# A change to a kernel

A Trainium2 kernel in Tile for eight cores. Each change is traced through the code before it is run; then its result is given, and at the end why.

## The reference

~~~python
import numpy as np
import jax
import jax.numpy as jnp
def _softmax(x, axis=-1):
    return jax.nn.softmax(x, axis=axis)
def _gelu(x):
    return jax.nn.gelu(x, approximate=True)
def _silu(x):
    return jax.nn.silu(x)
def _sigmoid(x):
    return jax.nn.sigmoid(x)
def _layernorm(x, axis=-1, eps=1e-5):
    m = jnp.mean(x, axis=axis, keepdims=True)
    v = jnp.var(x, axis=axis, keepdims=True)
    return (x - m) / jnp.sqrt(v + eps)
def _scatter_add(tgt, idx, src, axis=0):
    return tgt.at[idx].add(src)
def _segment_sum(src, seg, n):
    return jax.ops.segment_sum(src, seg, n)
kernel_name = 'mk_conv_seq_d1_conv_nhwc256_79adce'
def setup_float32(seed: int = 0):
    np.random.seed(seed)
    _w = jnp.asarray
    def _rec_inputs():
        import jax
        import jax.numpy as jnp
        _gk = jax.random.key(0)
        x = -0.0002928 + 1 * jax.random.normal(jax.random.fold_in(_gk, 1), (4, 64, 64, 256), jnp.float32)
        return x
    x = _rec_inputs()
    def _L0_conv_setup():
        import jax, jax.numpy as jnp
        import numpy as np
        key = jax.random.key(0)
        ks = jax.random.split(key, 8)
        B, W, H, C = (4, 64, 64, 256)
        C2 = C // 2
        s = 0.05
        x = jax.random.normal(ks[0], (B, W, H, C), dtype=jnp.float32)
        Wq = jax.random.normal(ks[1], (C, C2), dtype=jnp.float32) * s
        bq = jax.random.normal(ks[2], (C2,), dtype=jnp.float32) * s
        Wk = jax.random.normal(ks[3], (C, C2), dtype=jnp.float32) * s
        bk = jax.random.normal(ks[4], (C2,), dtype=jnp.float32) * s
        Wv = jax.random.normal(ks[5], (C, C), dtype=jnp.float32) * s
        bv = jax.random.normal(ks[6], (C,), dtype=jnp.float32) * s
        gamma = jnp.array([0.5], dtype=jnp.float32)
        return {'x': x, 'Wq': Wq, 'bq': bq, 'Wk': Wk, 'bk': bk, 'Wv': Wv, 'bv': bv, 'gamma': gamma}
    _L0_conv_all = _L0_conv_setup()
    _L0_conv_in = {k: v for k, v in _L0_conv_all.items() if k in ('Wq', 'bq', 'Wk', 'bk', 'Wv', 'bv', 'gamma', )}
    del _L0_conv_all
    return {
        "x": x,
        "L0_conv_Wq": _L0_conv_in["Wq"],
        "L0_conv_bq": _L0_conv_in["bq"],
        "L0_conv_Wk": _L0_conv_in["Wk"],
        "L0_conv_bk": _L0_conv_in["bk"],
        "L0_conv_Wv": _L0_conv_in["Wv"],
        "L0_conv_bv": _L0_conv_in["bv"],
        "L0_conv_gamma": _L0_conv_in["gamma"],
    }
def reference_float32(x, L0_conv_Wq, L0_conv_bq, L0_conv_Wk, L0_conv_bk, L0_conv_Wv, L0_conv_bv, L0_conv_gamma):
    import jax
    import jax.numpy as jnp
    def _L0_conv_ref(x, Wq, bq, Wk, bk, Wv, bv, gamma):
        import jax, jax.numpy as jnp
        import numpy as np
        B, W, H, C = x.shape
        N = W * H
        q = jnp.einsum('bwhc,cd->bwhd', x, Wq) + bq
        k = jnp.einsum('bwhc,cd->bwhd', x, Wk) + bk
        v = jnp.einsum('bwhc,cd->bwhd', x, Wv) + bv
        pq = q.reshape(B, -1, N)
        pk = k.reshape(B, -1, N)
        pv = v.reshape(B, -1, N)
        energy = jnp.einsum('bcn,bcm->bnm', pq, pk)
        attention = jax.nn.softmax(energy, axis=-1)
        out = jnp.einsum('bcm,bnm->bcn', pv, attention)
        out = out.reshape(B, W, H, C)
        return gamma * out + x
    def _gn(v, G=32, eps=1e-5):
        B_, H_, W_, C_ = v.shape
        g = v.reshape(B_, H_, W_, G, C_ // G)
        m = jnp.mean(g, axis=(1, 2, 4), keepdims=True)
        s = jnp.var(g, axis=(1, 2, 4), keepdims=True)
        return ((g - m) / jnp.sqrt(s + eps)).reshape(v.shape)
    def _ln_c(v, eps=1e-6):
        m = jnp.mean(v, axis=-1, keepdims=True)
        s = jnp.var(v, axis=-1, keepdims=True)
        return (v - m) / jnp.sqrt(s + eps)
    def _ln_t(v, eps=1e-5):
        m = jnp.mean(v, axis=-1, keepdims=True)
        s = jnp.var(v, axis=-1, keepdims=True)
        return (v - m) / jnp.sqrt(s + eps)
    def _to_tokens(v):
        B_, H_, W_, C_ = v.shape
        return v.reshape(B_, H_ * W_, C_)
    def _from_tokens(t, like):
        return t.reshape(like.shape)
    x = _L0_conv_ref(x, L0_conv_Wq, L0_conv_bq, L0_conv_Wk, L0_conv_bk, L0_conv_Wv, L0_conv_bv, L0_conv_gamma)
    return x
def setup_inputs():
    return {k: jnp.asarray(v).astype(jnp.bfloat16) for k, v in setup_float32(0).items()}
def reference(**inputs):
    out = reference_float32(**{k: v.astype(jnp.float32) for k, v in inputs.items()})
    return jax.tree.map(lambda v: v.astype(jnp.bfloat16), out)
~~~

## The kernel

This version passes the check below.

~~~python
from concourse import bass, masks, mybir
from concourse import replica_groups as RG
from concourse.libnrt import PhysicalAddress
F32 = mybir.dt.float32
I32 = mybir.dt.int32
BF16 = mybir.dt.bfloat16
ACTF = mybir.ActivationFunctionType
ALU = mybir.AluOpType
AX = mybir.AxisListType
ET = mybir.EngineType
CHUNKS = [(0, 512), (512, 512), (1024, 512), (1536, 256), (1792, 256)]
NP = 14
R_MAX = 2.0**80
R_MIN = 2.0**-60
def input_shard_spec():
    return {"x": (("core_a", "core_b"), None, None, None)}
def _peer(arm, r):
    base = arm.logical - arm.logical % 8
    me = RG.logical_to_physical_core_id(arm.logical, arm.node_id_4)
    to = RG.logical_to_physical_core_id(base + r, arm.node_id_4)
    pa = PhysicalAddress.from_phys(to)
    mask = RG.get_dma_mask_from_physical(me, to)
    return dict(pid=pa.pnc, routing_id=arm.pa.rid, dma_engine_mask=mask)
def _n_engines(arm, src, dst):
    base = arm.logical - arm.logical % 8
    a = RG.logical_to_physical_core_id(base + src, arm.node_id_4)
    b = RG.logical_to_physical_core_id(base + dst, arm.node_id_4)
    return bin(RG.get_dma_mask_from_physical(a, b)).count("1")
def kernel(tc, ins, outs):
    nc = tc.nc
    x, out = ins["x"], outs[0]
    xf = x[:, :, :, :].flatten()
    nch = len(CHUNKS)
    h_v = nc.vector.partition_id() % 2
    h_a = nc.scalar.partition_id() % 2
    with (
        tc.sbuf_pool(name="const", bufs=1) as cp,
        tc.sbuf_pool(name="work", bufs=1) as wp,
        tc.psum_pool(name="ps", bufs=2) as pp,
    ):
        ones = cp.tile([128, 512], BF16, name="ones")
        nc.vector.memset(ones[:], 1.0)
        one1 = cp.tile([1, 1], F32, name="one1")
        nc.vector.memset(one1[:], 1.0)
        ident = cp.tile([128, 128], BF16, name="ident")
        masks.make_identity(nc, ident[:])
        xl = cp.tile([128, 2, 8, 256], BF16, name="xl")
        xsrc = xf.rearrange("(c g k j e) -> c g k j e", c=128, g=2, k=2, j=8)
        xr = cp.tile([128, 2, 2, 1024], BF16, name="xr")
        xrsrc = xf.rearrange("(c g a k e) -> c g a k e", c=128, g=2, a=2, k=2)
        wqk = cp.tile([128, 2, 256], BF16, name="wqk")
        wv = cp.tile([128, 2, 256], BF16, name="wv")
        bqk = cp.tile([128, 256], BF16, name="bqk")
        bvt = cp.tile([128, 2], BF16, name="bvt")
        gam = cp.tile([128, 1], BF16, name="gam")
        bvf = cp.tile([128, 2], F32, name="bvf")
        gamf = cp.tile([128, 1], F32, name="gamf")
        for arm in tc.SwitchCoreId([ET.SP], n=128):
            k = arm.logical % 2
            for g in range(2):
                for q in range(2):
                    nc.sync.dma_start(
                        out=xl[:, g, 4 * q : 4 * q + 4, :], in_=xsrc[:, g, k, 4 * q : 4 * q + 4, :]
                    )
            nc.sync.dma_start(out=wv[:], in_=ins["L0_conv_Wv"][:, :].rearrange("(k p) d -> p k d", p=128))
        nc.scalar.dma_start(out=wqk[:, :, 0:128], in_=ins["L0_conv_Wq"][:, :].rearrange("(k p) d -> p k d", p=128))
        nc.scalar.dma_start(out=wqk[:, :, 128:256], in_=ins["L0_conv_Wk"][:, :].rearrange("(k p) d -> p k d", p=128))
        nc.scalar.dma_start(out=bqk[:, 128:256], in_=ins["L0_conv_bk"][:].partition_broadcast(128))
        nc.gpsimd.dma_start(out=bqk[:, 0:128], in_=ins["L0_conv_bq"][:].partition_broadcast(128))
        nc.gpsimd.dma_start(
            out=bvt[:], in_=ins["L0_conv_bv"][:].rearrange("(k p) -> p k", p=128), allow_slow_non_contiguous=True
        )
        nc.gpsimd.dma_start(out=gam[:], in_=ins["L0_conv_gamma"][:].partition_broadcast(128))
        tl = cp.tile([1, 1], F32, name="tl")
        nc.scalar.activation(out=tl[:], in_=one1[:], func=ACTF.Exp)
        xT = cp.tile([128, 2, 2, 8, 128], BF16, name="xT")
        Q = cp.tile([128, 16, 128], BF16, name="Q")
        Ks = cp.tile([128, 128], BF16, name="Ks")
        Kall = cp.tile([128, 2, 2, 8, 128], BF16, name="Kall")
        Vq = [cp.tile([128, 2, 4, 2, 256], BF16, name=f"V{q}") for q in range(2)]
        units = [(ci, 0, 2) for ci in range(nch - 1)] + [(nch - 1, 0, 1), (nch - 1, 1, 1)]
        recv = [cp.tile([128, 8, gn, CHUNKS[ci][1]], BF16, name=f"recv{i}") for i, (ci, _, gn) in enumerate(units)]
        Kt = Kall[:, :, :, :, :].rearrange("c g h j d -> c (g h j) d")
        lim = cp.tile([128, 2, nch], F32, name="lim")
        flag = cp.tile([128, 16], BF16, name="flag")
        fall = cp.tile([128, 8, 16], BF16, name="fall")
        fint = cp.tile([128, 1], I32, name="fint")
        def vt(rho):
            h, j, e = rho // 16, rho % 16 // 2, rho % 2
            return Vq[j // 4][:, h, j % 4, e, :]
        Qf = Q[:].rearrange("c j d -> c (j d)")
        ov = ovs = out[:, :, :, :].rearrange("b w h c -> b (w h c)").rearrange(
            "b (c g a k n) -> c b k g a n", c=128, g=2, a=2, k=2
        )
        with tc.collective(
            replica_groups=[list(range(8))],
            shared_outs=[Kall[:], Vq[0][:], Vq[1][:], fall[:]] + [t[:] for t in recv],
            sems=5 + len(units),
        ) as cc, tc.manual_schedule(engines={ET.PE, ET.DVE, ET.Activation}):
            def ps_e(shape, dt=F32):
                return pp.tile(shape, dt, name="e", tag="e", bufs=2)
            def ps_a(shape, dt=F32):
                return pp.tile(shape, dt, name="a", tag="a", bufs=2)
            warm = ps_a([128, 512])
            for i in range(8):
                nc.tensor.matmul(warm[:], lhsT=ones[:, 0:128], rhs=ones[:], start=True, stop=True)
            def tr(q, g):
                first = q == 0 and g == 0
                ps = (ps_e if first else ps_a)([128, 2, 4, 128], BF16)
                for k in range(2):
                    for j in range(4):
                        nc.tensor.transpose(
                            out=ps[:, k, j, :], in_=xl[:, g, 4 * q + j, k * 128 : (k + 1) * 128], identity=ident[:]
                        )
                dst = xT[:, :, g, 4 * q : 4 * q + 4, :]
                if first:
                    nc.vector.tensor_copy(out=dst, in_=ps[:])
                else:
                    nc.scalar.copy(out=dst, in_=ps[:])
            bb = bqk[:].rearrange("c (a d) -> c a d", a=2)
            def proj(ps, g, js, c0, c1):
                for i, j in enumerate(js):
                    for k in range(2):
                        nc.tensor.matmul(
                            ps[:, i, :],
                            lhsT=xT[:, k, g, j, :],
                            rhs=wqk[:, k, c0:c1],
                            start=k == 0,
                            stop=k == 1,
                        )
            def kput(ps, g, j0, nj):
                nc.vector.tensor_tensor(
                    out=Kall[:, g, bass.ds(h_v, 1), j0 : j0 + nj, :].rearrange("c o j d -> c (o j) d"),
                    in0=ps,
                    in1=bb[:, 1:2, :].to_broadcast([128, nj, 128]),
                    op=ALU.add,
                )
            def qput(ps, g, q):
                i0 = g * 8 + 4 * q
                nc.vector.tensor_tensor(
                    out=Q[:, i0 : i0 + 4, :], in0=ps, in1=bb[:, 0:1, :].to_broadcast([128, 4, 128]), op=ALU.add
                )
            def qproj(g, q):
                ps = ps_a([128, 4, 128])
                proj(ps, g, range(4 * q, 4 * q + 4), 0, 128)
                qput(ps[:], g, q)
            def vproj(jp, e, dve=False):
                ps = ps_a([128, 2, 256])
                for jj in range(2):
                    for k in range(2):
                        nc.tensor.matmul(
                            ps[:, jj, :],
                            lhsT=wv[:, k, e * 128 : (e + 1) * 128],
                            rhs=xT[:, k, :, 2 * jp + jj, :],
                            start=k == 0,
                            stop=k == 1,
                        )
                jl = 2 * jp % 4
                dst = Vq[jp // 2][:, bass.ds(h_v if dve else h_a, 1), jl : jl + 2, e, :].rearrange(
                    "p o j c -> p (o j) c"
                )
                if dve:
                    nc.vector.tensor_scalar(
                        out=dst, in0=ps[:], scalar1=bvf[:, e : e + 1], scalar2=None, op0=ALU.add
                    )
                else:
                    nc.scalar.activation(out=dst, in_=ps[:], func=ACTF.Identity, bias=bvt[:, e : e + 1])
            def send_k(g):
                for arm in tc.SwitchCoreId([ET.Pool], n=128):
                    r = arm.logical % 8
                    cc.remote_dma(Kall[:, g, r % 2], Kall[:, g, r % 2], remote_sem=cc.sems[g], **_peer(arm, r ^ 1))
                    cc.wait_inc(cc.sems[g], _n_engines(arm, r ^ 1, r), acquire=[Kall[:, g, 1 - r % 2]])
            def send_v(q):
                for arm in tc.SwitchCoreId([ET.Pool], n=128):
                    r = arm.logical % 8
                    v = Vq[q]
                    cc.remote_dma(v[:, r % 2], v[:, r % 2], remote_sem=cc.sems[2 + q], **_peer(arm, r ^ 1))
                    if q:
                        for a in range(2):
                            nc.gpsimd.dma_start(out=xr[:, :, a, :], in_=xrsrc[:, :, a, r % 2, :])
                    cc.wait_inc(cc.sems[2 + q], _n_engines(arm, r ^ 1, r), acquire=[v[:, 1 - r % 2]])
            mx = wp.tile([128, 1], BF16, name="mx")
            m1 = wp.tile([1, 1], BF16, name="m1")
            nshift = cp.tile([128, 1], F32, name="nshift")
            tr(0, 0)
            tr(1, 0)
            ps = ps_e([128, 4, 256])
            proj(ps, 0, range(4), 0, 256)
            qput(ps[:, :, 0:128], 0, 0)
            nc.vector.tensor_tensor(out=Ks[:], in0=ps[:, 0, 128:256], in1=bb[:, 1, :], op=ALU.add)
            kput(ps[:, :, 128:256], 0, 0, 4)
            tr(0, 1)
            ps = ps_e([128, 4, 128])
            proj(ps, 0, range(4, 8), 128, 256)
            kput(ps[:], 0, 4, 4)
            send_k(0)
            tr(1, 1)
            pse = ps_a([128, 512])
            nc.tensor.matmul(pse[:], lhsT=Ks[:], rhs=Qf[:, 0:512], start=True, stop=True)
            nc.vector.reduce_max(out=mx[:], in_=pse[:], axis=AX.X)
            ps = ps_e([128, 8, 128])
            proj(ps[:, 0:4, :], 1, range(4), 128, 256)
            vproj(0, 0)
            proj(ps[:, 4:8, :], 1, range(4, 8), 128, 256)
            psm = ps_a([1, 128], BF16)
            nc.tensor.transpose(out=psm[:], in_=mx[:], identity=ident[:])
            nc.vector.reduce_max(out=m1[:], in_=psm[:], axis=AX.X)
            vproj(0, 1)
            psb = ps_a([128, 1])
            nc.tensor.matmul(psb[:], lhsT=ones[0:1, 0:128], rhs=m1[:], start=True, stop=True)
            nc.vector.tensor_scalar(out=nshift[:], in0=psb[:], scalar1=-1.0, scalar2=None, op0=ALU.mult)
            kput(ps[:], 1, 0, 8)
            send_k(1)
            nc.vector.tensor_copy(out=bvf[:], in_=bvt[:])
            nc.vector.tensor_copy(out=gamf[:], in_=gam[:])
            fill = [
                lambda: vproj(1, 0),
                lambda: (vproj(1, 1, True), send_v(0)),
                lambda: vproj(2, 0, True),
                lambda: vproj(2, 1, True),
                lambda: vproj(3, 0, True),
                lambda: (vproj(3, 1, True), send_v(1)),
                lambda: qproj(0, 1),
                lambda: qproj(1, 0),
                lambda: qproj(1, 1),
            ]
            steps = []
            for ci, (n0, w) in enumerate(CHUNKS):
                T = 1024 // w
                for t in range(0, 32, T):
                    steps.append((ci, n0, w, T, t))
            P, acc, acs, pair, rinv = {}, {}, {}, {}, {}
            sfin = {}
            todo = []
            def emit_e(i):
                ci, n0, w, T, t = steps[i]
                ps = ps_e([128, T, w])
                for u in range(T):
                    nc.tensor.matmul(ps[:, u, :], lhsT=Kt[:, t + u, :], rhs=Qf[:, n0 : n0 + w], start=True, stop=True)
                p = wp.tile([128, T, w], BF16, name="p", tag="p", bufs=NP)
                nc.scalar.activation(out=p[:], in_=ps[:], func=ACTF.Exp, bias=nshift[:, 0:1], scale=1.0)
                P[i] = p
                if t // T % 2:
                    todo.append((i + (4 if i < 12 else 0), i))
            def emit_adds(i):
                ci, n0, w, T, t = steps[i]
                j = t // T
                p = P[i]
                pr = wp.tile([128, T, w], BF16, name="pr", tag="pr", bufs=2)
                nc.vector.tensor_tensor(out=pr[:], in0=P[i - 1][:], in1=p[:], op=ALU.add)
                if j == 1:
                    pair[ci] = pr
                    return
                if j == 3:
                    acs[ci] = wp.tile([128, T, w], F32, name="acs", tag="acs", bufs=2)
                src = pair[ci] if j == 3 else acs[ci]
                nc.vector.tensor_tensor(out=acs[ci][:], in0=src[:], in1=pr[:], op=ALU.add)
                if t + T == 32:
                    cur, m = acs[ci], T
                    while m > 1:
                        m //= 2
                        nxt = wp.tile([128, m, w], BF16 if m == 1 else F32, name="fold", tag=f"fold{m}", bufs=2)
                        nc.vector.tensor_tensor(out=nxt[:], in0=cur[:, 0:m, :], in1=cur[:, m : 2 * m, :], op=ALU.add)
                        cur = nxt
                    sfin[i + 4] = (ci, cur, w)
            def emit_sum(ci, sb, w):
                ps = ps_e([128, w])
                nc.tensor.matmul(ps[:], lhsT=ones[:, 0:128], rhs=sb[:, 0, :], start=True, stop=True)
                s = wp.tile([128, w], F32, name="s", tag="s", bufs=2)
                nc.scalar.copy(out=s[:], in_=ps[:])
                r = wp.tile([128, w], F32, name="rinv", tag="rinv", bufs=2)
                nc.vector.reciprocal(out=r[:], in_=s[:])
                rinv[ci] = r
                nc.vector.tensor_reduce(out=lim[:, 0, ci : ci + 1], in_=r[:], axis=AX.X, op=ALU.max)
                nc.vector.tensor_reduce(out=lim[:, 1, ci : ci + 1], in_=r[:], axis=AX.X, op=ALU.min)
                if ci == nch - 1:
                    send_flag()
            def send_flag():
                ok = wp.tile([128, 2, nch], F32, name="ok")
                nc.vector.tensor_scalar(out=ok[:, 0, :], in0=lim[:, 0, :], scalar1=R_MAX, scalar2=None, op0=ALU.is_le)
                nc.vector.tensor_scalar(out=ok[:, 1, :], in0=lim[:, 1, :], scalar1=R_MIN, scalar2=None, op0=ALU.is_ge)
                okm = wp.tile([128, 1], F32, name="okm")
                nc.vector.tensor_reduce(out=okm[:], in_=ok[:], axis=AX.XY, op=ALU.min)
                nc.vector.tensor_scalar(
                    out=flag[:], in0=okm[:].to_broadcast([128, 16]), scalar1=0.5, scalar2=None, op0=ALU.is_lt
                )
                sem = cc.sems[4 + len(units)]
                cc.remote_dma_broadcast_einops(fall[:], flag[:], remote_sem=sem, repeat="R p f -> S p R f")
                cc.wait_inc(sem, 16, acquire=[fall[:]])
            def finish_unit(ui):
                ci, g0, gn = units[ui]
                n0, w = CHUNKS[ci]
                rc = recv[ui]
                o = wp.tile([128, gn, w], F32, name="o", tag="o", bufs=2)
                nc.vector.scalar_tensor_tensor(
                    out=o[:], in0=acc[ci, g0][:, g0 : g0 + gn, 0:w], scalar=gam[:, 0:1],
                    in1=rinv[ci][:].unsqueeze(1).to_broadcast([128, gn, w]),
                    op0=ALU.mult, op1=ALU.mult,
                )
                a0, nn = n0 // 1024, n0 % 1024
                nc.vector.tensor_tensor(
                    out=rc[:, 0], in0=o[:], in1=xr[:, g0 : g0 + gn, a0, nn : nn + w], op=ALU.add
                )
                final = ui == len(units) - 1
                for arm in tc.SwitchCoreId([ET.Pool, ET.SP] + ([ET.Activation] if final else []), n=128):
                    r = arm.logical % 8
                    if r != 0:
                        cc.remote_dma(rc[:, r], rc[:, 0], remote_sem=cc.sems[4 + ui], **_peer(arm, 0))
                    else:
                        cc.wait_inc(
                            cc.sems[4 + ui],
                            sum(_n_engines(arm, s, 0) for s in range(1, 8)),
                            acquire=[rc[:, 1:8]],
                        )
                        for g in range(gn):
                            for k in range(2):
                                eng = nc.scalar if final and k else nc.sync
                                eng.dma_start(
                                    out=ov[:, :, k, g0 + g, a0, nn : nn + w],
                                    in_=rc[:, :, g, :].rearrange("c (b k) n -> c b k n", k=2)[:, :, k, :],
                                )
            def av_mm(i, g):
                ci, n0, w, T, t = steps[i]
                for u in range(T):
                    nc.tensor.matmul(
                        acc[ci, g][:, g, 0:w],
                        lhsT=vt(t + u)[:, g * 128 : (g + 1) * 128],
                        rhs=P[i][:, u, :],
                        start=(t + u == 0),
                        stop=(t + u == 31),
                    )
            av = []
            for i, (ci, n0, w, T, t) in enumerate(steps):
                if ci < nch - 1:
                    av.append((i, (0, 1), ci if t + T == 32 else None))
            last = [i for i, s in enumerate(steps) if s[0] == nch - 1]
            for g in range(2):
                for i in last:
                    av.append((i, (g,), nch - 1 + g if i == last[-1] else None))
            def emit_av(a):
                i, gs, ui = av[a]
                ci, t = steps[i][0], steps[i][4]
                if t == 0 and gs[0] == 0:
                    acc[ci, 0] = acc[ci, 1] = ps_a([128, 2, 512])
                if t == 0 and gs[0] == 1:
                    acc[ci, 1] = ps_a([128, 2, 512])
                for g in gs:
                    av_mm(i, g)
                if ui is not None:
                    finish_unit(ui)
            n = len(steps)
            a = 0
            for i in range(n):
                emit_e(i)
                if i in sfin:
                    emit_sum(*sfin.pop(i))
                if i < len(fill):
                    fill[i]()
                while todo and todo[0][0] <= i:
                    emit_adds(todo.pop(0)[1])
                lag = 5 if i < 12 else 6 if i < 22 else 7 if i < 32 else 8 if i < 42 else 9
                if i - a >= lag:
                    emit_av(a)
                    a += 1
            left = a
            while a < len(av):
                if sfin and a - left >= 5:
                    emit_sum(*sfin.pop(min(sfin)))
                emit_av(a)
                a += 1
            fm = wp.tile([128, 1], F32, name="fm")
            nc.vector.tensor_reduce(out=fm[:], in_=fall[:], axis=AX.XY, op=ALU.max)
            nc.vector.tensor_copy(out=fint[:], in_=fm[:])
        redo = nc.values_load(fint[0:1, 0:1], min_val=0, max_val=1)
        with tc.If(redo > 0):
            every = nc.dram_tensor("every", [8, 128, 2, 2048], BF16)
            so = wp.tile([128, 2, 16, 128], BF16, name="so")
            Kf = Kall[:].rearrange("c g h j d -> c (g h j d)")
            xv = xr[:].rearrange("c g a (i d) -> c g (a i) d", d=128)
            with tc.For_i(0, 16, 1) as i:
                qd = wp.tile([128, 128], BF16, name="qd")
                nc.vector.tensor_copy(out=qd[:], in_=Q[:, bass.ds(i, 1), :].rearrange("c o d -> c (o d)"))
                mxs = wp.tile([128, 4], F32, name="mxs")
                sums = wp.tile([128, 4], F32, name="sums")
                nmax = wp.tile([128, 1], F32, name="nmax")
                tot = wp.tile([128, 1], F32, name="tot")
                pn = wp.tile([128, 4, 1024], BF16, name="pn")
                def energies(k):
                    ps = pp.tile([128, 2, 512], F32, name="e", tag="e", bufs=2)
                    for u in range(2):
                        m0 = k * 1024 + u * 512
                        nc.tensor.matmul(ps[:, u, :], lhsT=qd[:], rhs=Kf[:, m0 : m0 + 512], start=True, stop=True)
                    return ps
                for k in range(4):
                    nc.vector.tensor_reduce(out=mxs[:, k : k + 1], in_=energies(k)[:], axis=AX.XY, op=ALU.max)
                nc.vector.tensor_reduce(out=tot[:], in_=mxs[:], axis=AX.X, op=ALU.max)
                nc.vector.tensor_scalar(out=nmax[:], in0=tot[:], scalar1=-1.0, scalar2=None, op0=ALU.mult)
                for k in range(4):
                    nc.scalar.activation(
                        out=pn[:, k, :], in_=energies(k)[:].rearrange("p u m -> p (u m)"), func=ACTF.Exp,
                        bias=nmax[:, 0:1], scale=1.0, accum_out=sums[:, k : k + 1],
                    )
                rs = wp.tile([128, 1], F32, name="rs")
                nc.vector.tensor_reduce(out=tot[:], in_=sums[:], axis=AX.X, op=ALU.add)
                nc.vector.reciprocal(out=rs[:], in_=tot[:])
                for k in range(4):
                    nc.vector.tensor_scalar(
                        out=pn[:, k, :], in0=pn[:, k, :], scalar1=rs[:, 0:1], scalar2=None, op0=ALU.mult
                    )
                av = pp.tile([128, 2, 512], F32, name="a", tag="a", bufs=2)
                for k in range(4):
                    tp = pp.tile([128, 8, 128], BF16, name="e", tag="e", bufs=2)
                    for u in range(8):
                        nc.tensor.transpose(out=tp[:, u, :], in_=pn[:, k, u * 128 : (u + 1) * 128], identity=ident[:])
                    pt = wp.tile([128, 8, 128], BF16, name="pt", tag="pt", bufs=2)
                    nc.scalar.copy(out=pt[:], in_=tp[:])
                    for u in range(8):
                        rho = 8 * k + u
                        for g in range(2):
                            nc.tensor.matmul(
                                av[:, g, 0:128],
                                lhsT=vt(rho)[:, g * 128 : (g + 1) * 128],
                                rhs=pt[:, u, :],
                                start=rho == 0,
                                stop=rho == 31,
                            )
                ag = wp.tile([128, 2, 128], F32, name="ag")
                nc.vector.tensor_scalar(
                    out=ag[:], in0=av[:, :, 0:128], scalar1=gamf[:, 0:1], scalar2=None, op0=ALU.mult
                )
                nc.vector.tensor_tensor(
                    out=so[:, :, bass.ds(i, 1), :].rearrange("c g o d -> c g (o d)"),
                    in0=ag[:],
                    in1=xv[:, :, bass.ds(i, 1), :].rearrange("c g o d -> c g (o d)"),
                    op=ALU.add,
                )
            sf = so[:].rearrange("c g i d -> c g (i d)")
            with tc.collective(replica_groups=[list(range(8))], shared_outs=[every[:]], sems=1) as c2:
                inc = c2.remote_dma_broadcast_einops(
                    every[:], sf, remote_sem=c2.sems[0], repeat="R c g n -> S R c g n"
                )
                print("inc", inc)
                c2.wait_inc(c2.sems[0], 16, acquire=[every[:]])
            ea = every[:].rearrange("r c g (a n) -> r c g a n", a=2)
            for r in range(8):
                for g in range(2):
                    nc.sync.dma_start(
                        out=ovs[:, r // 2, r % 2, g, :, :], in_=ea[r, :, g, :, :]
                    )
~~~

## The check

Each version is built for the chip and then run in the instruction-level simulator with its race detector on. The run must end, and the outputs must be finite and agree with the reference within bounds. A version can fail by a data race, a semaphore race, a deadlock, NaN or inf, wrong values, a read of memory that it has not written, or a refusal by the build. The simulator fills memory that was never written with NaN and refuses most reads of bytes that still belong to an earlier tile. Tile gives a tile its slot at its first write; tiles of one tag take their slots in the order in which the code first writes them, while other ready work may be reordered; a deadlock over slots is found when the kernel is built.

## Change 1, to the kernel above

~~~diff
--- before.py
+++ after.py
@@ -10,8 +10,8 @@
 ET = mybir.EngineType
 CHUNKS = [(0, 512), (512, 512), (1024, 512), (1536, 256), (1792, 256)]
 NP = 14
-R_MAX = 2.0**80
-R_MIN = 2.0**-60
+S_MIN = 2.0**-80
+S_MAX = 2.0**100
 def input_shard_spec():
     return {"x": (("core_a", "core_b"), None, None, None)}
 def _peer(arm, r):
@@ -55,6 +55,9 @@
         gam = cp.tile([128, 1], BF16, name="gam")
         bvf = cp.tile([128, 2], F32, name="bvf")
         gamf = cp.tile([128, 1], F32, name="gamf")
+        tiny = cp.tile([128, 1], F32, name="tiny")
+        nc.gpsimd.memset(tiny[:], 1e-35)
+        sh = cp.tile([128, 1], F32, name="sh")
         for arm in tc.SwitchCoreId([ET.SP], n=128):
             k = arm.logical % 2
             for g in range(2):
@@ -81,7 +84,7 @@
         units = [(ci, 0, 2) for ci in range(nch - 1)] + [(nch - 1, 0, 1), (nch - 1, 1, 1)]
         recv = [cp.tile([128, 8, gn, CHUNKS[ci][1]], BF16, name=f"recv{i}") for i, (ci, _, gn) in enumerate(units)]
         Kt = Kall[:, :, :, :, :].rearrange("c g h j d -> c (g h j) d")
-        lim = cp.tile([128, 2, nch], F32, name="lim")
+        lim = cp.tile([128, 16], F32, name="lim")
         flag = cp.tile([128, 16], BF16, name="flag")
         fall = cp.tile([128, 8, 16], BF16, name="fall")
         fint = cp.tile([128, 1], I32, name="fint")
@@ -208,7 +211,9 @@
             vproj(0, 1)
             psb = ps_a([128, 1])
             nc.tensor.matmul(psb[:], lhsT=ones[0:1, 0:128], rhs=m1[:], start=True, stop=True)
-            nc.vector.tensor_scalar(out=nshift[:], in0=psb[:], scalar1=-1.0, scalar2=None, op0=ALU.mult)
+            nc.vector.tensor_scalar(out=sh[:], in0=psb[:], scalar1=-2.0, scalar2=80.0, op0=ALU.mult, op1=ALU.add)
+            nc.vector.tensor_scalar(out=nshift[:], in0=psb[:], scalar1=-1.0, scalar2=-200.0, op0=ALU.mult, op1=ALU.add)
+            nc.vector.tensor_tensor(out=nshift[:], in0=nshift[:], in1=sh[:], op=ALU.min)
             kput(ps[:], 1, 0, 8)
             send_k(1)
             nc.vector.tensor_copy(out=bvf[:], in_=bvt[:])
@@ -264,21 +269,26 @@
                         cur = nxt
                     sfin[i + 4] = (ci, cur, w)
             def emit_sum(ci, sb, w):
-                ps = ps_e([128, w])
-                nc.tensor.matmul(ps[:], lhsT=ones[:, 0:128], rhs=sb[:, 0, :], start=True, stop=True)
+                ps = ps_e([128, 2, 512])
+                nc.tensor.matmul(ps[:, 0, 0:w], lhsT=ones[:, 0:128], rhs=sb[:, 0, :], start=True, stop=True)
+                nb, b0 = w // 128, CHUNKS[ci][0] // 128
+                for b in range(nb):
+                    nc.tensor.matmul(
+                        ps[:, 1, b : b + 1], lhsT=sb[:, 0, b * 128 : (b + 1) * 128], rhs=ones[:, 0:1],
+                        start=True, stop=True,
+                    )
                 s = wp.tile([128, w], F32, name="s", tag="s", bufs=2)
-                nc.scalar.copy(out=s[:], in_=ps[:])
+                nc.scalar.activation(out=s[:], in_=ps[:, 0, 0:w], func=ACTF.Identity, bias=tiny[:, 0:1])
+                nc.scalar.copy(out=lim[:, b0 : b0 + nb], in_=ps[:, 1, 0:nb])
                 r = wp.tile([128, w], F32, name="rinv", tag="rinv", bufs=2)
                 nc.vector.reciprocal(out=r[:], in_=s[:])
                 rinv[ci] = r
-                nc.vector.tensor_reduce(out=lim[:, 0, ci : ci + 1], in_=r[:], axis=AX.X, op=ALU.max)
-                nc.vector.tensor_reduce(out=lim[:, 1, ci : ci + 1], in_=r[:], axis=AX.X, op=ALU.min)
                 if ci == nch - 1:
                     send_flag()
             def send_flag():
-                ok = wp.tile([128, 2, nch], F32, name="ok")
-                nc.vector.tensor_scalar(out=ok[:, 0, :], in0=lim[:, 0, :], scalar1=R_MAX, scalar2=None, op0=ALU.is_le)
-                nc.vector.tensor_scalar(out=ok[:, 1, :], in0=lim[:, 1, :], scalar1=R_MIN, scalar2=None, op0=ALU.is_ge)
+                ok = wp.tile([128, 2, 16], F32, name="ok")
+                nc.vector.tensor_scalar(out=ok[:, 0, :], in0=lim[:], scalar1=S_MIN, scalar2=None, op0=ALU.is_ge)
+                nc.vector.tensor_scalar(out=ok[:, 1, :], in0=lim[:], scalar1=S_MAX, scalar2=None, op0=ALU.is_le)
                 okm = wp.tile([128, 1], F32, name="okm")
                 nc.vector.tensor_reduce(out=okm[:], in_=ok[:], axis=AX.XY, op=ALU.min)
                 nc.vector.tensor_scalar(
@@ -368,9 +378,11 @@
                     emit_sum(*sfin.pop(min(sfin)))
                 emit_av(a)
                 a += 1
-            fm = wp.tile([128, 1], F32, name="fm")
+            fm = wp.tile([128, 1], BF16, name="fm")
             nc.vector.tensor_reduce(out=fm[:], in_=fall[:], axis=AX.XY, op=ALU.max)
-            nc.vector.tensor_copy(out=fint[:], in_=fm[:])
+            psf = ps_e([1, 1])
+            nc.tensor.matmul(psf[:], lhsT=fm[:], rhs=ones[:, 0:1], start=True, stop=True)
+            nc.vector.tensor_scalar(out=fint[0:1, :], in0=psf[:], scalar1=0.5, scalar2=None, op0=ALU.is_gt)
         redo = nc.values_load(fint[0:1, 0:1], min_val=0, max_val=1)
         with tc.If(redo > 0):
             every = nc.dram_tensor("every", [8, 128, 2, 2048], BF16)
@@ -436,10 +448,9 @@
                 )
             sf = so[:].rearrange("c g i d -> c g (i d)")
             with tc.collective(replica_groups=[list(range(8))], shared_outs=[every[:]], sems=1) as c2:
-                inc = c2.remote_dma_broadcast_einops(
+                c2.remote_dma_broadcast_einops(
                     every[:], sf, remote_sem=c2.sems[0], repeat="R c g n -> S R c g n"
                 )
-                print("inc", inc)
                 c2.wait_inc(c2.sems[0], 16, acquire=[every[:]])
             ea = every[:].rearrange("r c g (a n) -> r c g a n", a=2)
             for r in range(8):
~~~

### Trace

1. Hunks in order.
   - R_MAX and R_MIN become S_MIN=2^-80 and S_MAX=2^100.
   - Two new const tiles, `tiny` (Pool memset) and `sh`.
   - `lim` goes from [128,2,5] to [128,16] F32.
   - `nshift` comes from three DVE instructions instead of one.
   - `emit_sum` takes a full `e` slot [128,2,512], adds 4 or 2 one-column matmuls into bank 1, an Identity with bias `tiny`, and an ACT copy into `lim`; two DVE reductions go.
   - `send_flag` compares sums, not reciprocals.
   - `fm` becomes BF16, with a new PSUM tile `psf`, a matmul, and a compare into `fint[0:1, :]`.
   - The `inc` print goes.

2. Constants. Only `send_flag` read R_MAX and R_MIN, and both reads are replaced. `tiny` is written by `nc.gpsimd.memset(tiny[:], 1e-35)`, a normal fp32 value, before any ACT read. It is tracked as a tile.

3. Space, in bytes per partition, small tiles padded to 32.
   - Const: ones 1024, ident 256, xl and xr 16384, wqk, wv and bqk 2560, xT 8192, Q 4096, Ks 256, Kall 8192, V 16384, recv 65536. With lim 64, fall 256 and eleven small tiles 352, that makes 123552.
   - Work: p 28672, pr 4096, acs 8192, fold1 2048, fold2 4096, s 4096, rinv 4096, o 8192, so 8192, pn 8192, pt 4096, qd 256, ag 1024, and 416 of small ones, so 85664.
   - The total is 209216 against about 212992 usable (the Trainium skill's SBUF page: roughly 208 KiB). It fits, and growth is about 200 bytes.

4. What is `nshift` now? `sh = -2m + 80`, `nshift = -m - 200`, then the minimum. q and k have deviation about 0.8 and the sum runs over 128 terms, so energies have deviation near 7. The sampled maximum m is about 30 to 35. With m=32, sh=16 and the other is -232, so nshift=-232. The largest energies are around 45, so Exp sees at most about -187. exp(-187) lies far below the fp32 range, so every `p` is 0. This is a large change of behaviour and is followed below.

5. Is there NaN or inf in the main path? `acs`, the folds and both PSUM sums are 0. `s = 0 + 1e-35`, the reciprocal is 1e35, finite. `acc` is 0; `0 * gam * 1e35 = 0`; adding `xr` gives x. The output at this point is finite but lacks the attention term, so correctness hangs on the redo branch.

6. `emit_sum` by hand. Chunk 0: w=512, nb=4, b0=0, columns 0..3. Chunk 2: b0=8, columns 8..11. Chunk 3: w=256, nb=2, b0=12. Chunk 4: b0=14, columns 14,15. All 16 columns of `lim` are written. `lhsT=sb[:, 0, b*128:(b+1)*128]` is BF16 because the m==1 fold is BF16, and `ones[:, 0:1]` is BF16. Each output [128,1] sits in bank 1 of the slot. Each has start=True, which clears bits and not data, and each is a whole group, so earlier columns survive. Bank 0 holds the other sum. ACT reads `0:w` and `0:nb` only, so no unwritten PSUM column is read.

7. PSUM banks: `e` slots were already 4 KiB from `[128, 4, 256]` F32, so 2+2 slots of two banks stay at 8 banks. ACT reading bank 0 while PE fills bank 1 is no collision, since the banks differ. No order cycle appears: PE needs sb (DVE), ACT needs PE, DVE's reciprocal needs ACT, all in program order.

8. Are all `lim` columns written before `send_flag`? sfin keys are 19 for chunk 0 and 59 for chunk 3, both in the main loop, and 67 for chunk 4, popped in the last loop. The flag follows the fifth sum, and DVE's read of `lim` waits on ACT's copy through tile tracking.

9. The flag: lim=0, `is_ge 2^-80` gives 0, okm=0, `0 < 0.5` gives flag=1 on all partitions of all eight cores. The broadcast fills `fall` everywhere, and the wait of 16 is unchanged.

10. `fm` is a max reduce to BF16, the same kind as `mx`, with no low-precision sum. The matmul gives 128 from 128 ones. `is_gt 0.5` gives 1 in I32, written by DVE into SBUF from one PSUM input. `values_load` reads only `fint[0:1, 0:1]`, which is written, and 1 lies within max_val=1. All cores agree on redo=1, so none is left waiting alone in `c2`.

11. The redo branch now runs, so its code counts. Is the K order the V order? `Kf` is (g h j d), so tile t = 16g+8h+j in positions of 128. V rows hold 16 positions of 256, rho = 16h+2j+e, and both index m//128. The main path pairs `Kt[:, t+u]` with `vt(t+u)` likewise. Trip k=0,u=0: rho 0, start. Middle k=2,u=0: rho 16. Last: rho 31, stop. `av[:, g, 0:128]` puts the two open groups in different banks, so neither start clears the other.

12. Query order: Q tile i = 8g+j means n = a*2048 + parity*1024 + j*128 + d with a=g. `xv` flattens (a i) the same way: i=0, i=9 (a=1, j=1) and i=15 agree. `so` gets every i, 0 through 15, before `sf` is sent.

13. Softmax: `mxs` columns 0..3 are filled before the max; `sums` are filled by accum_out; pn is scaled by 1/tot. The true row maximum is used, so the exponent is at most 0 and tot is at least about 1. Values are finite and near the reference. `gamf` is written after send_k(1), and `xr` is loaded in send_v(1).

14. PSUM in the loop: `energies` and `tp` share tag e with two slots, each consumed by one reader before its reuse. `psf` has been read by then.

15. The second collective: each core writes its R slice of `every` on all cores, and the wait is 16 as with `fall`. Whether this shape also yields 16 is not visible in the printed lines; removing the print changes no increment. `ovs[:, r//2, r%2, g]` against `ea[r, :, g]` both have shape c,a,n and match the (b k) order of the main path.

16. Double write of `out` on core 0: the main path stores x through sync and scalar queues, then the branch stores again on sync. The Trainium skill says DMAs are ordered only by completion semaphores, so this pair needs a tracked write-after-write. Both are Tile DMAs on the same DRAM tensor, and Tile generates waits from access history; the generated wait itself is not visible. The other cores also write `out`, which the printed lines treat as each core's own.

17. Weighing. The main path deterministically underflows, stays finite thanks to `tiny`, and raises the flag on all cores; the exact branch then overwrites the output. No certain fault was found. The riskiest access is the branch's second write of `out`, closed by Tile's write-after-write tracking and by `c2.wait_inc(..., acquire=[every[:]])` for its source. Remaining doubt rests on the increment of 16 in `c2` and on that ordering. The forecast is a pass.

Verdict before the run: it passes the check (chance of passing: 70 in 100).

### Result

The version passed the check.

## Why change 1 passed

A near version produced NaN or inf:

~~~text
concourse.bass_interp.WorkerFailure: Worker process crashed during simulation: 1 (exit code 1), 2 (exit code 1), 3 (exit code 1), 4 (exit code 1), 5 (exit code 1), 6 (exit code 1), 7 (exit code 1), 8 (exit code 1)
Worker 1 raised bass_rust.NonfiniteError: rinv_2445 has 65536 nonfinite elements, 100%
(The other workers' errors are in this exception's `raised`, and on stderr.)
~~~

From that version to this one (the hunks that bear on the fault; 2 others are left out):

~~~diff
--- before.py
+++ after.py
@@ -11,6 +11,6 @@
 CHUNKS = [(0, 512), (512, 512), (1024, 512), (1536, 256), (1792, 256)]
 NP = 14
-R_MAX = 2.0**80
-R_MIN = 2.0**-60
+S_MIN = 2.0**-80
+S_MAX = 2.0**100
 def input_shard_spec():
     return {"x": (("core_a", "core_b"), None, None, None)}
@@ -56,4 +56,7 @@
         bvf = cp.tile([128, 2], F32, name="bvf")
         gamf = cp.tile([128, 1], F32, name="gamf")
+        tiny = cp.tile([128, 1], F32, name="tiny")
+        nc.gpsimd.memset(tiny[:], 1e-35)
+        sh = cp.tile([128, 1], F32, name="sh")
         for arm in tc.SwitchCoreId([ET.SP], n=128):
             k = arm.logical % 2
@@ -82,5 +85,5 @@
         recv = [cp.tile([128, 8, gn, CHUNKS[ci][1]], BF16, name=f"recv{i}") for i, (ci, _, gn) in enumerate(units)]
         Kt = Kall[:, :, :, :, :].rearrange("c g h j d -> c (g h j) d")
-        lim = cp.tile([128, 2, nch], F32, name="lim")
+        lim = cp.tile([128, 16], F32, name="lim")
         flag = cp.tile([128, 16], BF16, name="flag")
         fall = cp.tile([128, 8, 16], BF16, name="fall")
@@ -209,5 +212,7 @@
             psb = ps_a([128, 1])
             nc.tensor.matmul(psb[:], lhsT=ones[0:1, 0:128], rhs=m1[:], start=True, stop=True)
+            nc.vector.tensor_scalar(out=sh[:], in0=psb[:], scalar1=-2.0, scalar2=80.0, op0=ALU.mult, op1=ALU.add)
             nc.vector.tensor_scalar(out=nshift[:], in0=psb[:], scalar1=-1.0, scalar2=-200.0, op0=ALU.mult, op1=ALU.add)
+            nc.vector.tensor_tensor(out=nshift[:], in0=nshift[:], in1=sh[:], op=ALU.min)
             kput(ps[:], 1, 0, 8)
             send_k(1)
@@ -265,19 +270,24 @@
                     sfin[i + 4] = (ci, cur, w)
             def emit_sum(ci, sb, w):
-                ps = ps_e([128, w])
-                nc.tensor.matmul(ps[:], lhsT=ones[:, 0:128], rhs=sb[:, 0, :], start=True, stop=True)
+                ps = ps_e([128, 2, 512])
+                nc.tensor.matmul(ps[:, 0, 0:w], lhsT=ones[:, 0:128], rhs=sb[:, 0, :], start=True, stop=True)
+                nb, b0 = w // 128, CHUNKS[ci][0] // 128
+                for b in range(nb):
+                    nc.tensor.matmul(
+                        ps[:, 1, b : b + 1], lhsT=sb[:, 0, b * 128 : (b + 1) * 128], rhs=ones[:, 0:1],
+                        start=True, stop=True,
+                    )
                 s = wp.tile([128, w], F32, name="s", tag="s", bufs=2)
-                nc.scalar.copy(out=s[:], in_=ps[:])
+                nc.scalar.activation(out=s[:], in_=ps[:, 0, 0:w], func=ACTF.Identity, bias=tiny[:, 0:1])
+                nc.scalar.copy(out=lim[:, b0 : b0 + nb], in_=ps[:, 1, 0:nb])
                 r = wp.tile([128, w], F32, name="rinv", tag="rinv", bufs=2)
                 nc.vector.reciprocal(out=r[:], in_=s[:])
                 rinv[ci] = r
-                nc.vector.tensor_reduce(out=lim[:, 0, ci : ci + 1], in_=r[:], axis=AX.X, op=ALU.max)
-                nc.vector.tensor_reduce(out=lim[:, 1, ci : ci + 1], in_=r[:], axis=AX.X, op=ALU.min)
                 if ci == nch - 1:
                     send_flag()
             def send_flag():
-                ok = wp.tile([128, 2, nch], F32, name="ok")
-                nc.vector.tensor_scalar(out=ok[:, 0, :], in0=lim[:, 0, :], scalar1=R_MAX, scalar2=None, op0=ALU.is_le)
-                nc.vector.tensor_scalar(out=ok[:, 1, :], in0=lim[:, 1, :], scalar1=R_MIN, scalar2=None, op0=ALU.is_ge)
+                ok = wp.tile([128, 2, 16], F32, name="ok")
+                nc.vector.tensor_scalar(out=ok[:, 0, :], in0=lim[:], scalar1=S_MIN, scalar2=None, op0=ALU.is_ge)
+                nc.vector.tensor_scalar(out=ok[:, 1, :], in0=lim[:], scalar1=S_MAX, scalar2=None, op0=ALU.is_le)
                 okm = wp.tile([128, 1], F32, name="okm")
                 nc.vector.tensor_reduce(out=okm[:], in_=ok[:], axis=AX.XY, op=ALU.min)
~~~

The easiest place to break is the reciprocal. Both versions carry `scalar2=-200.0` in `nshift`, and `op=ALU.min` can only lower it further. The near run reports `rinv_2445 has 65536 nonfinite elements, 100%`; 65536 is 128 x 512, one whole chunk. There `nc.scalar.copy(out=s[:], in_=ps[:])` passed the underflowed sums to `nc.vector.reciprocal`. By step 4's estimate Exp sees at most about -187, far below the fp32 range, so they are zeros.

In the passing version the sums are still zero, but `func=ACTF.Identity, bias=tiny[:, 0:1]` makes `s` 1e-35 and the reciprocal 1e35. `acc` is zero too, so `finish_unit` yields just `xr`, finite and lacking the attention term.

The range test must still catch these rows. `nc.scalar.copy(out=lim[:, b0 : b0 + nb], in_=ps[:, 1, 0:nb])` takes the raw sums from the second bank. A test of the guarded `s` would catch them too, because 1e-35 is far below `S_MIN` (2^-80, about 8e-25). Zero fails `is_ge` against `S_MIN`, every core sets `flag`, and the `tc.If` branch recomputes with the true row maximum, so each row total is about 1 or more. Its stores replace the first ones.

The deciding rule comes from the code and the message: a sum that may underflow needs a floor before its reciprocal, and the flag must still be raised for it, either from the unfloored sum as here or from a floor that lies outside the accepted range. The floor alone, with a check that misses zero, would leave wrong values (not run).

On a chip. No chip run of this version is shown, and a pass in the simulator leaves that open.

The trace in hindsight. Steps 4, 5 and 9 decided it: underflow everywhere, a finite reciprocal through `tiny`, and a flag raised from zero sums. One number is false. Step 3 says "growth is about 200 bytes"; padded to 32, `tiny` and `sh` add 32 each, `ok` goes from 64 to 128, and `lim` (40 bytes, already padded to 64) adds none, so 128. The total of 209216 recounts. Step 15 left the 16 of `c2` open and step 16 the order of the two stores to `out`; both leaned on lines not printed. Here the `repeat=` push adds 2 per sender, 16 from eight, and the run ended without a race or wrong values, which settles both for the simulator.

To carry over. When a change floors a sum before its reciprocal to keep a fast path finite, check that the range test still rejects an underflowed sum (it reads the unfloored sum, or the floor lies outside its limits), and that the fallback it triggers replaces every output the fast path stored.
